# A change to a kernel

A Trainium2 kernel in Tile. Each change is traced through the code before it is run; then its result is given, and at the end why.

## The kernel

This version passes the check below. Parts that the changes do not touch are left out, as marked.

~~~python
from contextlib import ExitStack
from functools import partial
import concourse.bass as bass
import concourse.tile as tile
from concourse import mybir
from concourse.ap import dram_disjoint_views
from concourse.masks import make_identity
from concourse._compat import with_exitstack
F32 = mybir.dt.float32
I32 = mybir.dt.int32
BF16 = mybir.dt.bfloat16
U32 = mybir.dt.uint32
AF = mybir.ActivationFunctionType
ALU = mybir.AluOpType
AX = mybir.AxisListType
PSUM = bass.MemoryType.PSUM
P = 128
BIG = 3.0e38
LN_EPS = 1e-5
ATTN_EPS = 1.1920928955078125e-07
@with_exitstack
def macaron_kernel(
# ... lines 23 to 34 left out
    ws2: bass.AP,
    ws3: bass.AP,
    bs2: bass.AP,
    bcol: bass.AP,
    out: bass.AP,
):
    nc = tc.nc
    B, N, D = x.shape
    E = wexp.shape[1]
    WROW = wexp.shape[2]
    HD = 16
    H = D // HD
    NT = N // P
    NC = D // P
    NS = ws1.shape[1] // P
    TB = 512
    TPB = TB // P
    NB = N // TB
    NG = 4
    EPG = E // NG
    T = B * N
    K = 2
    RB = 256
    NR = RB // P
    NBLK = (K * T) // RB + E - 1
    CAP = T + RB
    DR = D + 8
    SKIP = 1 << 24
    HT = TPB
    VL = 8
    N1 = ((T - N) * K - E * (RB - 1)) // RB // VL * VL
    NBH = -(-max(N1, NBLK - N1 + 1) // VL) * VL
    MB = T // RB
    USUAL = (K * T) // RB + E // 2 + 2
    GC = P // HT
    const = ctx.enter_context(tc.tile_pool(name="const", bufs=1))
    wp = ctx.enter_context(tc.tile_pool(name="weights", bufs=1))
    xpool = ctx.enter_context(tc.tile_pool(name="xres", bufs=4))
    big = ctx.enter_context(tc.tile_pool(name="big", bufs=3))
    mid = ctx.enter_context(tc.tile_pool(name="mid", bufs=3))
    rp = ctx.enter_context(tc.tile_pool(name="route", bufs=1))
    ps_h = ctx.enter_context(tc.tile_pool(name="ps_h", bufs=2, space=PSUM))
    ps_y = ctx.enter_context(tc.tile_pool(name="ps_y", bufs=2, space=PSUM))
    ps_m = ctx.enter_context(tc.tile_pool(name="ps_m", bufs=2, space=PSUM))
    x_v = x.rearrange("b (p j) d -> b p j d", p=P)
    out_v = out.rearrange("b (p j) d -> b p j d", p=P)
    xs_d = tc.dram_tile([E * CAP + RB, DR], F32, name="xs_d")
    xs_views = dram_disjoint_views(xs_d, B * NT * K + E + 2)
    ys_d = tc.dram_tile([K * T, D], F32, name="ys_d")
    ys_views = dram_disjoint_views(ys_d, NBLK * NR)
    ys_v = ys_d.rearrange("(k b p j) d -> k b p j d", k=K, b=B, p=P)
    xk_d = [tc.dram_tile([P, NT, D], F32, name=f"xk_{b}") for b in range(B)]
    xt_d = [tc.dram_tile([NB, P, NC, TB], F32, name=f"xt_{b}") for b in range(B)]
    def load_x(b, src, pieces=1):
        xt = xpool.tile([P, NT, D], F32, tag="x", name=f"x_{b}")
        n = NT // pieces
        for i in range(pieces):
            nc.sync.dma_start(
                out=xt[:, i * n : (i + 1) * n, :], in_=src[:, i * n : (i + 1) * n, :]
            )
        return xt
    xs = {0: load_x(0, x_v[0], 4)}
    ws1_sb = wp.tile([P, NC, NS * P], F32, name="ws1_sb")
    ws3_sb = wp.tile([P, NC, NS * P], F32, name="ws3_sb")
    ws2_sb = wp.tile([P, NS, D], F32, name="ws2_sb")
    nc.sync.dma_start(out=ws1_sb[:], in_=ws1.rearrange("(c p) i -> p c i", p=P))
    nc.sync.dma_start(out=ws3_sb[:], in_=ws3.rearrange("(c p) i -> p c i", p=P))
    gwT = wp.tile([P, NC, GC], F32, name="gwT")
    nc.vector.memset(gwT[:], 0.0)
    nc.sync.dma_start(out=gwT[:, :, 0:E], in_=gate_wT.rearrange("(c p) e -> p c e", p=P))
    bc = const.tile([P, 2 * NS], F32, name="bc")
# ... lines 106 to 108 left out
    gb = const.tile([P, E], F32, name="gb")
    nc.sync.dma_start(out=gb[:], in_=gate_b.partition_broadcast(P))
    hb2 = const.tile([P, D], F32, name="hb2")
    nc.sync.dma_start(out=hb2[:], in_=bs2.partition_broadcast(P))
    nc.vector.tensor_scalar(hb2[:], hb2[:], 0.5, None, ALU.mult)
    bpj = const.tile([P, D], F32, name="bpj")
    nc.sync.dma_start(out=bpj[:], in_=b_proj.partition_broadcast(P))
    wall = wp.tile([P, E, WROW], F32, name="wall")
    wqk_sb = wp.tile([P, NC, 2 * D], F32, name="wqk_sb")
    wv_sb = wp.tile([P, NC, D], F32, name="wv_sb")
    wproj_sb = wp.tile([P, NC, D], F32, name="wproj_sb")
    def load_late_weights():
        for g in range(4):
            es = slice(g * E // 4, (g + 1) * E // 4)
            nc.sync.dma_start(out=wall[:, es, :], in_=wexp[:, es, :])
        nc.sync.dma_start(out=wqk_sb[:], in_=w_qkT.rearrange("(c p) f -> p c f", p=P))
        nc.sync.dma_start(out=wv_sb[:], in_=w_v.rearrange("(c p) f -> p c f", p=P))
        nc.sync.dma_start(out=wproj_sb[:], in_=w_projT.rearrange("(c p) f -> p c f", p=P))
    ident = const.tile([P, P], F32, name="ident")
    make_identity(nc, ident[:])
    eps_ln = const.tile([P, 1], F32, name="eps_ln")
    nc.gpsimd.memset(eps_ln[:], LN_EPS)
    early = rp.tile([P, 1], F32, tag="rstd", name="early", bufs=2)
    nc.scalar.activation(early[:], eps_ln[:], AF.Sqrt)
    def ramp(n, first, step, name):
        t = const.tile([P, n], F32, name=name)
        nc.gpsimd.iota(
            t[:], pattern=[[step, n]], base=first, channel_multiplier=0,
            allow_small_or_imprecise_dtypes=True,
        )
        return t
    rev = ramp(E, E, -1, "rev")
    eoff = ramp(E, 0, CAP, "eoff")
    iblk = ramp(NBH, 0, 1, "iblk")
    gm1 = ramp(NG, -1, 1, "gm1")
    before = const.tile([P, NG, NG], F32, name="before")
# ... lines 145 to 149 left out
    headmask = const.tile([P, P // HD, HD], F32, name="headmask")
# ... lines 151 to 160 left out
    ones = const.tile([P, P], F32, name="ones")
    nc.gpsimd.memset(ones[:], 1.0)
    ones_c = const.tile([P, P], BF16, name="ones_c")
    nc.gpsimd.memset(ones_c[:], 1.0)
    nlow = const.tile([P, P], BF16, name="nlow")
# ... lines 166 to 168 left out
        base=0, channel_multiplier=1,
    )
    scanm = const.tile([P, E, NT], F32, name="scanm")
    nc.gpsimd.memset(scanm[:], 1.0)
    nc.gpsimd.memset(scanm[:, :, 0:1], 0.0)
    cwh = [const.tile([P, NT, K], F32, name=f"cwh_{b}") for b in range(B)]
    def half(tag, shape, name, dtype=F32):
        bufs = {"xn": 8, "xnT": 6, "k": 2}[tag]
        return big.tile(shape, dtype, tag=tag, name=name, bufs=bufs)
    def layernorm(xt, name, res, width, parts=1):
        n = NT // parts
        for part in range(parts):
            mv = rp.tile([P, n, 2], F32, tag="mv", name=f"mv_{name}_{part}", bufs=2)
            for t in range(n):
                st = rp.tile([P, 6], F32, tag="st", name=f"st_{name}_{part}_{t}", bufs=4)
# ... lines 184 to 187 left out
            rstd = rp.tile([P, n], F32, tag="rstd", name=f"rstd_{name}_{part}", bufs=2)
            nc.scalar.activation(rstd[:], mv[:, :, 1], AF.Sqrt, bias=eps_ln[:])
            nc.vector.reciprocal(rstd[:], rstd[:])
            nmr = rp.tile([P, n], F32, tag="nmr", name=f"nmr_{name}_{part}", bufs=2)
# ... lines 192 to 204 left out
    def transposed(xns, name, res):
        for nb, xn in enumerate(xns):
            xnT = half("xnT", [P, NC, TB], f"xnT_{name}_{nb}")
            for c in range(NC):
                pt = ps_m.tile([P, TPB, P], F32, tag="m", name=f"pt_{name}_{nb}_{c}")
                for t in range(TPB):
                    nc.tensor.transpose(
                        pt[:, t, :], xn[:, t, c * P : (c + 1) * P], ident[:]
                    )
                nc.scalar.copy(xnT[:, c, :], pt.rearrange("p t n -> p (t n)"))
            res.append(xnT)
            yield
    def tile_of(halves, c, j):
        return halves[j // HT][:, c, (j % HT) * P : (j % HT + 1) * P]
    def pick_first_max(vals, n, name, oh):
        mx = rp.tile([P, NT], F32, tag="mx", name=f"mx_{name}")
# ... lines 221 to 231 left out
    def new_base(which):
        base = rp.tile([P, E], F32, tag="base", name=f"base_{which}", bufs=2)
        nc.gpsimd.tensor_copy(base[:], eoff[:])
        return base
    def route(base, which, b, xns, xnT, fine=False):
        name = f"{which}_{b}"
        pgT = ps_m.tile([P, NB, P], F32, tag="m", name=f"pgT_{name}")
# ... lines 239 to 246 left out
        gT = mid.tile([P, NB, P], F32, tag="hb", name=f"gT_{name}", bufs=2)
        nc.scalar.copy(gT[:], pgT[:])
        yield
        pgs = ps_m.tile([P, NT, GC], F32, tag="m", name=f"pg_{name}")
# ... lines 251 to 256 left out
        sm = rp.tile([P, NT], F32, tag="sm", name=f"sm_{name}")
        pr = rp.tile([P, NT, E], F32, tag="pr", name=f"pr_{name}")
# ... lines 259 to 269 left out
        sc = rp.tile([P, NT, E], F32, tag="sc", name=f"sc_{name}")
# ... lines 271 to 275 left out
        hi = rp.tile([P, npair], F32, tag="hi", name=f"hi_{name}")
        lo = rp.tile([P, npair], F32, tag="lo", name=f"lo_{name}")
# ... lines 278 to 280 left out
        lv = lo.rearrange("p (g two) -> p g two", two=2)
        gs = rp.tile([P, NT, NG], F32, tag="gs", name=f"gs_{name}")
        g2 = rp.tile([P, NT * NG], F32, tag="g2", name=f"g2_{name}")
        l2 = rp.tile([P, NT * NG], F32, tag="l2", name=f"l2_{name}")
# ... lines 285 to 291 left out
        cg = rp.tile([P, NT, NG, NG], F32, tag="cum", name=f"cg_{name}")
# ... lines 293 to 299 left out
        won = rp.tile([P, NT, NG], F32, tag="won", name=f"won_{name}")
        lost = rp.tile([P, NT, NG], F32, tag="lost", name=f"lost_{name}")
# ... lines 302 to 314 left out
        oh = rp.tile([P, NT, K, E], F32, tag="oh", name=f"oh_{name}")
        rest = rp.tile([P, NT, E], F32, tag="sel", name=f"rest_{name}")
# ... lines 317 to 320 left out
        sel = rp.tile([P, E, NT], BF16, tag="sel", name=f"sel_{name}")
        cum = rp.tile([P, E, NT], BF16, tag="cum", name=f"cum_{name}")
# ... lines 323 to 331 left out
        pr_ = ps_m.tile([P, E * NT + E], F32, tag="m", name=f"prk_{name}")
# ... lines 333 to 344 left out
        tmp2 = rp.tile([P, NT, K, E], F32, tag="tmp", name=f"tmpw_{name}")
# ... lines 346 to 348 left out
        cw = rp.tile([P, NT, K], F32, tag="cw", name=f"cw_{name}", bufs=2)
        nc.vector.tensor_reduce(cw[:], tmp2[:], axis=AX.X, op=ALU.add)
        nc.gpsimd.tensor_scalar(cwh[b][:], cw[:], 0.5, None, ALU.mult)
        rk = rp.tile([P, E, NT], F32, tag="sc", name=f"rk_{name}")
# ... lines 353 to 357 left out
        tmp = rp.tile([P, NT, K, E], F32, tag="tmp", name=f"tmp_{name}")
# ... lines 359 to 363 left out
        row = rp.tile([P, NT, K], F32, tag="row", name=f"row_{name}")
        nc.vector.tensor_reduce(row[:], tmp[:], axis=AX.X, op=ALU.add)
        rowi = rp.tile([P, NT, K], I32, tag="rowi", name=f"rowi_{name}", bufs=2)
        nc.vector.tensor_copy(rowi[:], row[:])
        yield
        for k in range(K):
            for nb in range(NB):
                xn = xns[nb]
                nc.gpsimd.iota(
                    xn[:, :, D:DR], pattern=[[1, HT], [0, DR - D]],
                    base=k * T + b * N + nb * HT, channel_multiplier=NT,
                    allow_small_or_imprecise_dtypes=True,
                )
                for t in range(HT):
                    j = nb * HT + t
                    v = xs_views[(b * NT + j) * K + k]
                    nc.gpsimd.indirect_dma_start(
                        out=v[:, :],
                        out_offset=bass.IndirectOffsetOnAxis(
                            ap=rowi[:, j, k : k + 1], axis=0
                        ),
                        in_=xn[:, t, :], in_offset=None,
                    )
                    if fine:
                        yield
                if not fine:
                    yield
    def counts(base, name):
        cnt = rp.tile([1, E], F32, tag="cnt", name=f"cnt_{name}", bufs=2)
        nc.vector.tensor_tensor(cnt[:], base[0:1, :], eoff[0:1, :], ALU.subtract)
        nc.vector.tensor_scalar(cnt[:], cnt[:], 1.0 / RB, None, ALU.mult)
        return cnt
    def whole(cnt, name, op):
        more = half("xn", [1, E, MB], f"more_{name}")
        nc.vector.tensor_tensor(
            more[:], cnt[:].unsqueeze(2).to_broadcast([1, E, MB]),
            iblk[0:1, 0:MB].unsqueeze(1).to_broadcast([1, E, MB]), op,
        )
        nblk = rp.tile([1, E], F32, tag="nb", name=f"nb_{name}")
        nc.vector.tensor_reduce(nblk[:], more[:], axis=AX.X, op=ALU.add)
        return nblk
    def listed(nblk, off, name, res):
        end = rp.tile([1, E], F32, tag="end", name=f"end_{name}")
        nc.vector.tensor_tensor_scan(end[:], ones[0:1, 0:E], nblk[:], 0.0, ALU.mult, ALU.add)
        after = half("xn", [1, NBH, E], f"after_{name}", BF16)
        nc.vector.tensor_tensor(
            after[:], iblk[0:1, :].unsqueeze(2).to_broadcast([1, NBH, E]),
            end[:].unsqueeze(1).to_broadcast([1, NBH, E]), ALU.is_ge,
        )
        ev = rp.tile([1, NBH], F32, tag="ev", name=f"ev_{name}")
        rv = rp.tile([1, NBH], F32, tag="rv", name=f"rv_{name}")
        ok = rp.tile([1, NBH], F32, tag="ok", name=f"ok_{name}")
        nc.vector.tensor_reduce(ev[:], after[:], axis=AX.X, op=ALU.add)
        yield
        step = nblk
        if off is not None:
            step = rp.tile([1, E], F32, tag="step", name=f"step_{name}")
            nc.vector.tensor_tensor(step[:], nblk[:], off[:], ALU.add)
            nc.vector.tensor_tensor(
                step[:, 0 : E - 1], step[:, 0 : E - 1], off[:, 1:E], ALU.subtract
            )
        nc.vector.tensor_tensor(
            after[:], after[:], step[:].unsqueeze(1).to_broadcast([1, NBH, E]), ALU.mult
        )
        nc.vector.tensor_reduce(rv[:], after[:], axis=AX.X, op=ALU.add)
        yield
        nc.vector.tensor_scalar(ok[:], ev[:], float(E), float(RB), ALU.is_lt, ALU.mult)
        nc.vector.tensor_tensor(rv[:], iblk[0:1, :], rv[:], ALU.subtract)
        if off is not None:
            nc.vector.tensor_tensor(
                rv[:], rv[:], off[:, 0:1].to_broadcast([1, NBH]), ALU.add
            )
        nc.vector.tensor_tensor(rv[:], rv[:], ok[:], ALU.mult)
        nc.vector.scalar_tensor_tensor(rv[:], ev[:], float(CAP), rv[:], ALU.mult, ALU.add)
        if off is not None:
            nc.vector.tensor_copy(rv[:, NBLK - N1 : NBLK - N1 + 1], end[:, E - 1 : E])
        rmap = rp.tile([1, NBH], I32, tag="rmap", name=f"rmap_{name}", bufs=2)
        nc.vector.tensor_copy(rmap[:], rv[:])
        nc.vector.tensor_scalar(ev[:], ev[:], float(E - 1), None, ALU.min)
        emap = rp.tile([1, NBH], I32, tag="emap", name=f"emap_{name}", bufs=2)
        nc.vector.tensor_copy(emap[:], ev[:])
        res.append((emap, rmap))
        yield
    def first_map(base, which):
        name = f"{which}a"
        cnt = counts(base, name)
        nc.vector.tensor_scalar(cnt[:], cnt[:], -1.0, None, ALU.add)
        nblk = whole(cnt, name, ALU.is_ge)
        maps = []
        for _ in listed(nblk, None, name, maps):
            pass
        end = rp.tile([1, E], F32, tag="done", name=f"done_{name}", bufs=2)
        nc.vector.tensor_tensor_scan(end[:], ones[0:1, 0:E], nblk[:], 0.0, ALU.mult, ALU.add)
        nc.vector.tensor_tensor(end[:], end[:], nblk[:], ALU.subtract)
        nc.vector.tensor_scalar(end[:], end[:], -1.0, float(N1), ALU.mult, ALU.add)
        nc.vector.tensor_scalar(end[:], end[:], 0.0, None, ALU.max)
        nc.vector.tensor_tensor(end[:], end[:], nblk[:], ALU.min)
        fill = half("xn", [P, NR, DR], f"fill_{which}")
        nc.gpsimd.memset(fill[:], 0.0)
        nc.gpsimd.memset(fill[:, :, D : D + 1], float(SKIP))
        return maps, end, fill
    def second_map(base, which, maps, done):
        name = f"{which}b"
        last = rp.tile([1, E], I32, tag="last", name=f"last_{which}")
        nc.vector.tensor_copy(last[:], base[0:1, :])
        nblk = whole(counts(base, name), name, ALU.is_gt)
        nc.vector.tensor_tensor(nblk[:], nblk[:], done[:], ALU.subtract)
        yield last
        yield from listed(nblk, done, name, maps)
    def fill_up(last, fill):
        v = xs_views[B * NT * K + E]
        nc.sync.dma_start(
            out=v[E * CAP : E * CAP + RB, :].rearrange("(p s) d -> p s d", s=NR), in_=fill[:]
        )
        for e in range(E):
            if e % VL == 0:
                _, lv = nc.values_load_multi_w_load_instructions(
                    last[0:1, e : e + VL], engines=[mybir.EngineType.SP],
                    min_val=0, max_val=E * CAP - RB,
                    skip_runtime_bounds_check_because="counts of rows are at most all tokens",
                )
            v = xs_views[B * NT * K + e]
            nc.sync.dma_start(
                out=v[bass.ds(lv[e % VL], RB), :].rearrange("(p s) d -> p s d", s=NR),
                in_=fill[:],
            )
            if e % 2:
                yield
    def behind(routing, base, which, maps, done, fill):
        for _ in range(7):
            next(routing)
            yield
        other = second_map(base, which, maps, done)
        last = next(other)
        yield
        fills = fill_up(last, fill)
        live = True
        while live:
            live = False
            for g in (routing, routing, other, fills):
                if next(g, StopIteration) is not StopIteration:
                    live = True
                    yield
    def blocks(maps, which, steps, between):
        ENG = mybir.EngineType
        W2 = 2 * NC * P + 2
        evals, rvals = {}, {}
        xg, b2c, wc, at, xgT, hh = {}, {}, {}, {}, {}, {}
        def values(g):
            if g * VL >= NBLK:
                return
            emap, rmap = maps[g * VL >= N1]
            o = g * VL % N1
            _, rvals[g] = nc.values_load_multi_w_load_instructions(
                rmap[0:1, o : o + VL], engines=[ENG.SP],
                min_val=0, max_val=E * CAP,
                skip_runtime_bounds_check_because="the lists hold such values only",
            )
            _, evals[g] = nc.values_load_multi_w_load_instructions(
                emap[0:1, o : o + VL], engines=[ENG.SP, ENG.DVE, ENG.PE],
                min_val=0, max_val=E - 1,
                skip_runtime_bounds_check_because="the lists hold such values only",
            )
        def rows(i):
            xg[i] = mid.tile([P, NR, DR], F32, tag="u1", name=f"xg_{which}_{i}", bufs=4)
            src = xs_views[B * NT * K + E + 1] if 0 < i < N1 else xs_d
            nc.sync.dma_start(
                out=xg[i][:],
                in_=src[bass.ds(rvals[i // VL][i % VL], RB), :].rearrange(
                    "(p s) d -> p s d", s=NR
                ),
            )
        def bias(i):
            b2c[i] = mid.tile([P, D], F32, tag="b2c", name=f"b2c_{which}_{i}", bufs=4)
            nc.sync.dma_start(
                out=b2c[i][:],
                in_=be2[bass.ds(evals[i // VL][i % VL], 1), :].to_broadcast([P, D]),
            )
        def weights(i):
            wc[i] = big.tile([P, W2], F32, tag="wc", name=f"wc_{which}_{i}", bufs=3)
            nc.vector.tensor_copy(
                wc[i][:].unsqueeze(1), wall[:, bass.ds(evals[i // VL][i % VL], 1), 0:W2]
            )
        def transpose(i):
            pt = ps_m.tile([P, NC, RB], F32, tag="m", name=f"pxg_{which}_{i}")
            for s in range(NR):
                for c in range(NC):
                    nc.tensor.transpose(
                        pt[:, c, s * P : (s + 1) * P], xg[i][:, s, c * P : (c + 1) * P],
                        ident[:],
                    )
            xgT[i] = mid.tile([P, NC, RB], F32, tag="u2", name=f"xgT_{which}_{i}", bufs=3)
            nc.scalar.copy(xgT[i][:], pt[:])
            at[i] = mid.tile([P, NR, 1], I32, tag="at", name=f"at_{which}_{i}", bufs=6)
            nc.vector.tensor_copy(at[i][:], xg[i][:, :, D : D + 1])
            xg.pop(i)
        def first(i):
            p1 = ps_h.tile([P, RB], F32, tag="p1", name=f"q1_{which}_{i}")
            p3 = ps_h.tile([P, RB], F32, tag="p3", name=f"q3_{which}_{i}")
            w, t = wc.pop(i), xgT.pop(i)
            for pt_, o in ((p1, 0), (p3, NC * P)):
                for c in range(NC):
                    nc.tensor.matmul(
                        pt_[:], w[:, o + c * P : o + (c + 1) * P], t[:, c, :],
                        start=(c == 0), stop=(c == NC - 1),
                    )
            h = mid.tile([P, RB], F32, tag="hb", name=f"hb_{which}_{i}", bufs=2)
            nc.scalar.activation(h[:], p1[:], AF.Silu, bias=w[:, W2 - 2 : W2 - 1])
            nc.vector.scalar_tensor_tensor(
                h[:], p3[:], w[:, W2 - 1 : W2], h[:], ALU.add, ALU.mult
            )
            hh[i] = h
        def second(i):
            py = ps_y.tile([P, NR, D], F32, tag="y", name=f"qy_{which}_{i}")
            yo = mid.tile([P, NR, D], F32, tag="u3", name=f"yo_{which}_{i}", bufs=4)
            h, a, b2 = hh.pop(i), at.pop(i), b2c.pop(i)
            w2 = wall[:, bass.ds(evals[i // VL][i % VL], 1), W2 : W2 + D]
            for s in range(NR):
                nc.tensor.matmul(
                    py[:, s : s + 1, :], h[:, s * P : (s + 1) * P], w2, start=True, stop=True
                )
            nc.vector.tensor_tensor(
                yo[:], py[:], b2[:].unsqueeze(1).to_broadcast([P, NR, D]), ALU.add
            )
            for s in range(NR):
                nc.gpsimd.indirect_dma_start(
                    out=ys_views[i * NR + s][:, :],
                    out_offset=bass.IndirectOffsetOnAxis(ap=a[:, s, 0:1], axis=0),
                    in_=yo[:, s, :], in_offset=None,
                    bounds_check=K * T - 1, oob_is_err=False,
                )
        AHEAD = 4
        BIAS = 2
        def pipeline(lo, hi):
            if lo % VL:
                values(lo // VL)
            for i in range(lo, lo + AHEAD):
                if i % VL == 0:
                    values(i // VL)
                rows(i)
                if i < lo + BIAS:
                    bias(i)
            weights(lo)
            weights(lo + 1)
            transpose(lo)
            for i in range(lo, hi + 1):
                n = i + AHEAD
                if n < hi:
                    if n % VL == 0:
                        values(n // VL)
                    rows(n)
                if i + BIAS < hi:
                    bias(i + BIAS)
                if i + 2 < hi:
                    weights(i + 2)
                if i + 1 < hi:
                    transpose(i + 1)
                if i < hi:
                    first(i)
                if i > lo:
                    second(i - 1)
                if lo == 0:
                    next(steps, None)
                    for act in between.get(i, ()):
                        act()
        with tc.manual_schedule():
            pipeline(0, USUAL)
            _, (mv,) = nc.values_load_multi_w_load_instructions(
                maps[1][1][0:1, NBLK - N1 : NBLK - N1 + 1],
                engines=[ENG.SP, ENG.DVE, ENG.PE, ENG.Activation, ENG.Pool],
                min_val=0, max_val=NBLK - N1,
                skip_runtime_bounds_check_because="there are at most so many blocks",
            )
            with tc.If(mv > USUAL - N1):
                pipeline(USUAL, NBLK)
    def shared_units(xt, xnT, name):
        for nb in range(NB):
            nc.vector.tensor_tensor(
                xt[:, nb * HT : (nb + 1) * HT, :], xt[:, nb * HT : (nb + 1) * HT, :],
                hb2[:].unsqueeze(1).to_broadcast([P, HT, D]), ALU.add,
            )
            hs = []
            for s in range(NS):
                p1 = ps_h.tile([P, TB], F32, tag="p1", name=f"p1_{name}_{nb}_{s}")
                p3 = ps_h.tile([P, TB], F32, tag="p3", name=f"p3_{name}_{nb}_{s}")
                for pt, w in ((p1, ws1_sb), (p3, ws3_sb)):
                    for c in range(NC):
                        nc.tensor.matmul(
                            pt[:], w[:, c, s * P : (s + 1) * P], xnT[nb][:, c, :],
                            start=(c == 0), stop=(c == NC - 1),
                        )
                h = mid.tile([P, TB], F32, tag="u2", name=f"hs_{name}_{nb}_{s}", bufs=3)
                nc.scalar.activation(h[:], p1[:], AF.Silu, bias=bc[:, s : s + 1])
                nc.vector.scalar_tensor_tensor(
                    h[:], p3[:], bc[:, NS + s : NS + s + 1], h[:], ALU.add, ALU.mult
                )
                hs.append(h)
                yield
            for t0 in range(0, TPB, 2):
                py = ps_y.tile([P, 2, D], F32, tag="y", name=f"py_{name}_{nb}_{t0}")
                for t in (t0, t0 + 1):
                    for s in range(NS):
                        nc.tensor.matmul(
                            py[:, t - t0, :], hs[s][:, t * P : (t + 1) * P], ws2_sb[:, s, :],
                            start=(s == 0), stop=(s == NS - 1),
                        )
                j = nb * TPB + t0
                nc.vector.scalar_tensor_tensor(
                    xt[:, j : j + 2, :], py[:], 0.5, xt[:, j : j + 2, :], ALU.mult, ALU.add
                )
                yield
    def combine(which, b, xt):
        for j in range(0, NT, 2):
            for k in range(K):
                y = mid.tile([P, 2, D], F32, tag="u1", name=f"y_{which}_{b}_{j}_{k}", bufs=4)
                nc.sync.dma_start(out=y[:], in_=ys_v[k, b, :, j : j + 2, :])
                for t in range(2):
                    nc.vector.scalar_tensor_tensor(
                        xt[:, j + t, :], y[:, t, :], cwh[b][:, j + t, k : k + 1],
                        xt[:, j + t, :], ALU.mult, ALU.add,
                    )
            yield
    def attention(b, xt, axn, axnT):
        kh, qh = [], []
        ks = mid.tile([P, NB, D], F32, tag="u3", name=f"ks_{b}", bufs=4)
        pgs = [
            ps_h.tile([P, D], F32, tag="p3", name=f"pgs_{b}_{c}") for c in range(NC)
# ... lines 691 to 694 left out
        for j in range(NT):
# ... lines 696 to 699 left out
            pk = ps_h.tile([P, 2, D], F32, tag="p1", name=f"pk_{b}_{j}")
# ... lines 701 to 717 left out
        pks = ps_y.tile([P, D], F32, tag="y", name=f"pks_{b}")
# ... lines 719 to 722 left out
        ksb = mid.tile([P, D], F32, tag="b2c", name=f"ksb_{b}", bufs=4)
        nc.scalar.copy(ksb[:], pks[:])
        gs = big.tile([P, NC, D], F32, tag="wc", name=f"gsum_{b}", bufs=3)
# ... lines 726 to 729 left out
        for nb in range(NB):
            den = rp.tile([P, HT, H], F32, tag="den", name=f"den_{b}_{nb}", bufs=1)
# ... lines 732 to 745 left out
        cm = mid.tile([P, NC, P], F32, tag="hb", name=f"cm_{b}", bufs=2)
        for c2 in range(NC):
            pcx = ps_h.tile([P, P], F32, tag="p3", name=f"pcx_{b}_{c2}")
# ... lines 749 to 754 left out
        mm = big.tile([P, NC, D], F32, tag="wc", name=f"mm_{b}", bufs=3)
        for c2 in range(NC):
            pm = ps_y.tile([P, D], F32, tag="y", name=f"pm_{b}_{c2}")
# ... lines 758 to 761 left out
        for j in range(0, NT, 2):
            pp = ps_y.tile([P, 2, D], F32, tag="y", name=f"pp_{b}_{j}")
# ... lines 764 to 771 left out
    def part(gen, n):
        for _ in range(n):
            next(gen, None)
            yield
    def run(*gens):
        live = [g for g in gens if g is not None]
        while live:
            for g in list(live):
                if next(g, StopIteration) is StopIteration:
                    live.remove(g)
    xns, xnTs = {}, {}
    def normed(which, b):
        xns[b], xnTs[b] = [], []
        parts = NT // 2 if (which, b) == (0, 0) else 1
        yield from layernorm(xs[b], f"f{which}_{b}", xns[b], DR, parts)
        yield from transposed(xns[b], f"f{which}_{b}", xnTs[b])
    LATE = 3
    base = new_base(0)
    for r in range(B + 1):
# ... lines 791 to 794 left out
        s = r - 2
        routing = None
        if r >= 1:
            routing = route(base, 0, r - 1, xns.pop(r - 1), xnTs[r - 1], r == B)
        if r == B:
            maps, done, fill = first_map(base, 0)
            steps = behind(routing, base, 0, maps, done, fill)
        if r == B - 1:
            run(routing)
        run(
            normed(0, r) if r < B else None,
            routing if r < B else part(routing, 2),
            shared_units(xs[s], xnTs.pop(s), f"s0_{s}") if s >= 0 else None,
        )
        if 0 <= s < B - LATE:
            nc.sync.dma_start(out=xk_d[s][:], in_=xs.pop(s)[:])
    tc.no_sync_barrier()
    def park(b, j):
        nc.sync.dma_start(out=xk_d[b][:, j : j + 1, :], in_=xs[b][:, j : j + 1, :])
    def fetch(b, j):
        if j == 0:
            xs[b] = xpool.tile([P, NT, D], F32, tag="x", name=f"xf_{b}")
        nc.sync.dma_start(out=xs[b][:, j : j + 1, :], in_=xk_d[b][:, j : j + 1, :])
    def by_block(first, acts):
        return {first + i: [a] for i, a in enumerate(acts)}
    moves = [partial(fetch, 0, j) for j in range(NT)]
    for b in range(B - LATE, B - 1):
        moves += [partial(park, b, j) for j in range(NT)]
    moves += [partial(fetch, 1, j) for j in range(NT)]
    blocks(maps, 0, steps, by_block(N1, moves))
    for b in range(B - LATE, B - 1):
        xs.pop(b)
    s = B - 1
    late = shared_units(xs[s], xnTs.pop(s), f"s0_{s}")
    base = new_base(1)
    axns, last = {}, []
    def begin(b):
        yield from combine(0, b, xs[b])
        axns[b] = ([], [])
        yield from layernorm(xs[b], f"a{b}", axns[b][0], D)
        yield from transposed(axns[b][0], f"a{b}", axns[b][1])
    def finish(b):
        yield from normed(1, b)
        if b < B - LATE:
            nc.sync.dma_start(out=xk_d[b][:], in_=xs.pop(b)[:])
            for nb in range(NB):
                nc.sync.dma_start(out=xt_d[b][nb], in_=xnTs[b][nb][:])
        if b == B - 1:
            last.extend(first_map(base, 1))
        routing = route(base, 1, b, xns.pop(b), xnTs[b], b == B - 1)
        if b == B - 1:
            last.append(routing)
            routing = part(routing, 2)
        yield from routing
    for r in range(B + 2):
# ... lines 850 to 859 left out
        if r == 0:
            nc.sync.dma_start(out=xk_d[B - 1][:], in_=xs.pop(B - 1)[:])
        if r == B - 2:
            xs[B - 1] = load_x(B - 1, xk_d[B - 1])
# ... lines 864 to 866 left out
    def reload(b):
        xs[b] = load_x(b, xk_d[b])
        xnTs[b] = []
        for nb in range(NB):
            xnT = half("xnT", [P, NC, TB], f"xnTr_{b}_{nb}")
            nc.sync.dma_start(out=xnT[:], in_=xt_d[b][nb])
            xnTs[b].append(xnT)
    def reload_part(b, nb, c):
        if (nb, c) == (0, 0):
            xnTs[b] = []
        if c == 0:
            xnTs[b].append(half("xnT", [P, NC, TB], f"xnTr_{b}_{nb}"))
        nc.sync.dma_start(out=xnTs[b][nb][:, c, :], in_=xt_d[b][nb][:, c, :])
    moves = [partial(fetch, 0, j) for j in range(NT)]
    moves += [partial(reload_part, 0, nb, c) for nb in range(NB) for c in range(NC)]
    maps, done, fill, routing = last
    blocks(maps, 1, behind(routing, base, 1, maps, done, fill), by_block(N1, moves))
    late = list(range(B - LATE, B))
    for b in range(B - LATE):
        if b + 1 < B - LATE:
            reload(b + 1)
        run(
            shared_units(xs[b], xnTs.pop(b), f"s1_{b}"),
            combine(1, late[0], xs[late[0]]) if late else None,
            combine(1, b, xs[b]),
        )
        for o in (late.pop(0), b) if late else (b,):
            nc.sync.dma_start(out=out_v[o], in_=xs.pop(o)[:])
_SHAPE = (8, 1024, 256)
def kernel(**inputs):
    import numpy as _np
    import concourse.bacc as _bacc
    from concourse.bass_utils import run_bass_kernel_spmd as _run
    a = {k: _np.asarray(v) for k, v in inputs.items()}
    f = lambda n: a["L0_ffn_" + n]
    E, NS = f("be1").shape[0], f("bs1").shape[0] // P
    D = f("We1").shape[1]
# ... lines 904 to 910 left out
        axis=2,
# ... lines 912 to 932 left out
    for name, v in given.items():
        v = _np.ascontiguousarray(v)
        arrays[f"in_{name}_dram"] = v
        args.append(
            nc.dram_tensor(
# ... lines 938 to 940 left out
    args.append(nc.dram_tensor("out_0_dram", _SHAPE, F32, kind="ExternalOutput").ap())
# ... lines 942 to 946 left out
~~~

## The check

Each version is built for the chip and then run in the instruction-level simulator with its race detector on. The run must end, and the outputs must be finite and agree with the reference within bounds. A version can fail by a data race, a semaphore race, a deadlock, NaN or inf, wrong values, a read of memory that it has not written, or a refusal by the build. The simulator fills memory that was never written with NaN and refuses most reads of bytes that still belong to an earlier tile. Tile gives a tile its slot at its first write; tiles of one tag take their slots in the order in which the code first writes them, while other ready work may be reordered; a deadlock over slots is found when the kernel is built.

## Change 1, to the kernel above

~~~diff
--- before.py
+++ after.py
@@ -56,16 +56,17 @@
     K = 2
     RB = 256
     NR = RB // P
-    NBLK = (K * T) // RB + E - 1
-    CAP = T + RB
+    CAP = T + P
     DR = D + 8
     SKIP = 1 << 24
     HT = TPB
     VL = 8
     N1 = ((T - N) * K - E * (RB - 1)) // RB // VL * VL
-    NBH = -(-max(N1, NBLK - N1 + 1) // VL) * VL
-    MB = T // RB
-    USUAL = (K * T) // RB + E // 2 + 2
+    N2 = -(-((K * T - E) // P + E - NR * N1) // VL) * VL
+    NBLK = N1 + N2 // NR
+    NBH = -(-max(N1, N2 + 1) // VL) * VL
+    MB = T // P
+    USUAL = (K * T) // RB + E // NR // 2 + 1
     GC = P // HT
     const = ctx.enter_context(tc.tile_pool(name="const", bufs=1))
     wp = ctx.enter_context(tc.tile_pool(name="weights", bufs=1))
@@ -388,10 +389,10 @@
                         yield
                 if not fine:
                     yield
-    def counts(base, name):
+    def counts(base, name, unit):
         cnt = rp.tile([1, E], F32, tag="cnt", name=f"cnt_{name}", bufs=2)
         nc.vector.tensor_tensor(cnt[:], base[0:1, :], eoff[0:1, :], ALU.subtract)
-        nc.vector.tensor_scalar(cnt[:], cnt[:], 1.0 / RB, None, ALU.mult)
+        nc.vector.tensor_scalar(cnt[:], cnt[:], 1.0 / unit, None, ALU.mult)
         return cnt
     def whole(cnt, name, op):
         more = half("xn", [1, E, MB], f"more_{name}")
@@ -402,7 +403,7 @@
         nblk = rp.tile([1, E], F32, tag="nb", name=f"nb_{name}")
         nc.vector.tensor_reduce(nblk[:], more[:], axis=AX.X, op=ALU.add)
         return nblk
-    def listed(nblk, off, name, res):
+    def listed(nblk, off, name, res, unit):
         end = rp.tile([1, E], F32, tag="end", name=f"end_{name}")
         nc.vector.tensor_tensor_scan(end[:], ones[0:1, 0:E], nblk[:], 0.0, ALU.mult, ALU.add)
         after = half("xn", [1, NBH, E], f"after_{name}", BF16)
@@ -410,10 +411,9 @@
             after[:], iblk[0:1, :].unsqueeze(2).to_broadcast([1, NBH, E]),
             end[:].unsqueeze(1).to_broadcast([1, NBH, E]), ALU.is_ge,
         )
-        ev = rp.tile([1, NBH], F32, tag="ev", name=f"ev_{name}")
-        rv = rp.tile([1, NBH], F32, tag="rv", name=f"rv_{name}")
-        ok = rp.tile([1, NBH], F32, tag="ok", name=f"ok_{name}")
-        nc.vector.tensor_reduce(ev[:], after[:], axis=AX.X, op=ALU.add)
+        lists = half("xn", [1, 3, NBH], f"lists_{name}")
+        ev, rv, ok = (lists[:, i, :] for i in range(3))
+        nc.vector.tensor_reduce(ev, after[:], axis=AX.X, op=ALU.add)
         yield
         step = nblk
         if off is not None:
@@ -425,32 +425,32 @@
         nc.vector.tensor_tensor(
             after[:], after[:], step[:].unsqueeze(1).to_broadcast([1, NBH, E]), ALU.mult
         )
-        nc.vector.tensor_reduce(rv[:], after[:], axis=AX.X, op=ALU.add)
-        yield
-        nc.vector.tensor_scalar(ok[:], ev[:], float(E), float(RB), ALU.is_lt, ALU.mult)
-        nc.vector.tensor_tensor(rv[:], iblk[0:1, :], rv[:], ALU.subtract)
+        nc.vector.tensor_reduce(rv, after[:], axis=AX.X, op=ALU.add)
+        yield
+        nc.vector.tensor_scalar(ok, ev, float(E), float(unit), ALU.is_lt, ALU.mult)
+        nc.vector.tensor_tensor(rv, iblk[0:1, :], rv, ALU.subtract)
         if off is not None:
             nc.vector.tensor_tensor(
-                rv[:], rv[:], off[:, 0:1].to_broadcast([1, NBH]), ALU.add
-            )
-        nc.vector.tensor_tensor(rv[:], rv[:], ok[:], ALU.mult)
-        nc.vector.scalar_tensor_tensor(rv[:], ev[:], float(CAP), rv[:], ALU.mult, ALU.add)
+                rv, rv, off[:, 0:1].to_broadcast([1, NBH]), ALU.add
+            )
+        nc.vector.tensor_tensor(rv, rv, ok, ALU.mult)
+        nc.vector.scalar_tensor_tensor(rv, ev, float(CAP), rv, ALU.mult, ALU.add)
         if off is not None:
-            nc.vector.tensor_copy(rv[:, NBLK - N1 : NBLK - N1 + 1], end[:, E - 1 : E])
+            nc.vector.tensor_copy(rv[:, N2 : N2 + 1], end[:, E - 1 : E])
         rmap = rp.tile([1, NBH], I32, tag="rmap", name=f"rmap_{name}", bufs=2)
-        nc.vector.tensor_copy(rmap[:], rv[:])
-        nc.vector.tensor_scalar(ev[:], ev[:], float(E - 1), None, ALU.min)
+        nc.vector.tensor_copy(rmap[:], rv)
+        nc.vector.tensor_scalar(ev, ev, float(E - 1), None, ALU.min)
         emap = rp.tile([1, NBH], I32, tag="emap", name=f"emap_{name}", bufs=2)
-        nc.vector.tensor_copy(emap[:], ev[:])
+        nc.vector.tensor_copy(emap[:], ev)
         res.append((emap, rmap))
         yield
     def first_map(base, which):
         name = f"{which}a"
-        cnt = counts(base, name)
+        cnt = counts(base, name, RB)
         nc.vector.tensor_scalar(cnt[:], cnt[:], -1.0, None, ALU.add)
         nblk = whole(cnt, name, ALU.is_ge)
         maps = []
-        for _ in listed(nblk, None, name, maps):
+        for _ in listed(nblk, None, name, maps, RB):
             pass
         end = rp.tile([1, E], F32, tag="done", name=f"done_{name}", bufs=2)
         nc.vector.tensor_tensor_scan(end[:], ones[0:1, 0:E], nblk[:], 0.0, ALU.mult, ALU.add)
@@ -458,35 +458,31 @@
         nc.vector.tensor_scalar(end[:], end[:], -1.0, float(N1), ALU.mult, ALU.add)
         nc.vector.tensor_scalar(end[:], end[:], 0.0, None, ALU.max)
         nc.vector.tensor_tensor(end[:], end[:], nblk[:], ALU.min)
-        fill = half("xn", [P, NR, DR], f"fill_{which}")
+        nc.vector.tensor_scalar(end[:], end[:], float(NR), None, ALU.mult)
+        fill = half("xn", [P, DR], f"fill_{which}")
         nc.gpsimd.memset(fill[:], 0.0)
-        nc.gpsimd.memset(fill[:, :, D : D + 1], float(SKIP))
+        nc.gpsimd.memset(fill[:, D : D + 1], float(SKIP))
         return maps, end, fill
     def second_map(base, which, maps, done):
         name = f"{which}b"
         last = rp.tile([1, E], I32, tag="last", name=f"last_{which}")
         nc.vector.tensor_copy(last[:], base[0:1, :])
-        nblk = whole(counts(base, name), name, ALU.is_gt)
+        nblk = whole(counts(base, name, P), name, ALU.is_gt)
         nc.vector.tensor_tensor(nblk[:], nblk[:], done[:], ALU.subtract)
         yield last
-        yield from listed(nblk, done, name, maps)
+        yield from listed(nblk, done, name, maps, P)
     def fill_up(last, fill):
         v = xs_views[B * NT * K + E]
-        nc.sync.dma_start(
-            out=v[E * CAP : E * CAP + RB, :].rearrange("(p s) d -> p s d", s=NR), in_=fill[:]
-        )
+        nc.sync.dma_start(out=v[E * CAP : E * CAP + P, :], in_=fill[:])
         for e in range(E):
             if e % VL == 0:
                 _, lv = nc.values_load_multi_w_load_instructions(
                     last[0:1, e : e + VL], engines=[mybir.EngineType.SP],
-                    min_val=0, max_val=E * CAP - RB,
+                    min_val=0, max_val=E * CAP - P,
                     skip_runtime_bounds_check_because="counts of rows are at most all tokens",
                 )
             v = xs_views[B * NT * K + e]
-            nc.sync.dma_start(
-                out=v[bass.ds(lv[e % VL], RB), :].rearrange("(p s) d -> p s d", s=NR),
-                in_=fill[:],
-            )
+            nc.sync.dma_start(out=v[bass.ds(lv[e % VL], P), :], in_=fill[:])
             if e % 2:
                 yield
     def behind(routing, base, which, maps, done, fill):
@@ -509,41 +505,57 @@
         W2 = 2 * NC * P + 2
         evals, rvals = {}, {}
         xg, b2c, wc, at, xgT, hh = {}, {}, {}, {}, {}, {}
-        def values(g):
-            if g * VL >= NBLK:
-                return
-            emap, rmap = maps[g * VL >= N1]
-            o = g * VL % N1
-            _, rvals[g] = nc.values_load_multi_w_load_instructions(
+        def values(i):
+            n, lst = (NR, 1) if i >= N1 else (1, 0)
+            emap, rmap = maps[lst]
+            o = (i - lst * N1) * n // VL * VL
+            _, rl = nc.values_load_multi_w_load_instructions(
                 rmap[0:1, o : o + VL], engines=[ENG.SP],
                 min_val=0, max_val=E * CAP,
                 skip_runtime_bounds_check_because="the lists hold such values only",
             )
-            _, evals[g] = nc.values_load_multi_w_load_instructions(
+            _, el = nc.values_load_multi_w_load_instructions(
                 emap[0:1, o : o + VL], engines=[ENG.SP, ENG.DVE, ENG.PE],
                 min_val=0, max_val=E - 1,
                 skip_runtime_bounds_check_because="the lists hold such values only",
             )
+            b0 = lst * N1 + o // n
+            for k in range(VL // n):
+                rvals[b0 + k] = rl[k * n : (k + 1) * n]
+                evals[b0 + k] = el[k * n : (k + 1) * n]
+        def begins(i):
+            return i % VL == 0 if i < N1 else (i - N1) % (VL // NR) == 0
         def rows(i):
             xg[i] = mid.tile([P, NR, DR], F32, tag="u1", name=f"xg_{which}_{i}", bufs=4)
-            src = xs_views[B * NT * K + E + 1] if 0 < i < N1 else xs_d
-            nc.sync.dma_start(
-                out=xg[i][:],
-                in_=src[bass.ds(rvals[i // VL][i % VL], RB), :].rearrange(
-                    "(p s) d -> p s d", s=NR
-                ),
-            )
+            if i < N1:
+                src = xs_views[B * NT * K + E + 1] if i else xs_d
+                nc.sync.dma_start(
+                    out=xg[i][:],
+                    in_=src[bass.ds(rvals[i][0], RB), :].rearrange("(p s) d -> p s d", s=NR),
+                )
+                return
+            for s in range(NR):
+                nc.sync.dma_start(
+                    out=xg[i][:, s, :], in_=xs_d[bass.ds(rvals[i][s], P), :]
+                )
         def bias(i):
-            b2c[i] = mid.tile([P, D], F32, tag="b2c", name=f"b2c_{which}_{i}", bufs=4)
-            nc.sync.dma_start(
-                out=b2c[i][:],
-                in_=be2[bass.ds(evals[i // VL][i % VL], 1), :].to_broadcast([P, D]),
-            )
+            if i < N1:
+                b2c[i] = mid.tile([P, 1, D], F32, tag="b2c", name=f"b2c_{which}_{i}", bufs=4)
+            else:
+                b2c[i] = half("xn", [P, NR, D], f"b2c_{which}_{i}")
+            for s, e in enumerate(evals[i]):
+                nc.sync.dma_start(
+                    out=b2c[i][:, s, :], in_=be2[bass.ds(e, 1), :].to_broadcast([P, D])
+                )
         def weights(i):
-            wc[i] = big.tile([P, W2], F32, tag="wc", name=f"wc_{which}_{i}", bufs=3)
-            nc.vector.tensor_copy(
-                wc[i][:].unsqueeze(1), wall[:, bass.ds(evals[i // VL][i % VL], 1), 0:W2]
-            )
+            if i < N1:
+                wc[i] = big.tile([P, 1, W2], F32, tag="wc", name=f"wc_{which}_{i}", bufs=3)
+            else:
+                wc[i] = half("xn", [P, NR, W2], f"wc_{which}_{i}")
+            for s, e in enumerate(evals[i]):
+                nc.vector.tensor_copy(
+                    wc[i][:, s : s + 1, :], wall[:, bass.ds(e, 1), 0:W2]
+                )
         def transpose(i):
             pt = ps_m.tile([P, NC, RB], F32, tag="m", name=f"pxg_{which}_{i}")
             for s in range(NR):
@@ -561,29 +573,34 @@
             p1 = ps_h.tile([P, RB], F32, tag="p1", name=f"q1_{which}_{i}")
             p3 = ps_h.tile([P, RB], F32, tag="p3", name=f"q3_{which}_{i}")
             w, t = wc.pop(i), xgT.pop(i)
+            n = RB // len(evals[i])
+            parts = [(s, slice(s * n, (s + 1) * n)) for s in range(RB // n)]
             for pt_, o in ((p1, 0), (p3, NC * P)):
-                for c in range(NC):
-                    nc.tensor.matmul(
-                        pt_[:], w[:, o + c * P : o + (c + 1) * P], t[:, c, :],
-                        start=(c == 0), stop=(c == NC - 1),
-                    )
+                for s, cs in parts:
+                    for c in range(NC):
+                        nc.tensor.matmul(
+                            pt_[:, cs], w[:, s, o + c * P : o + (c + 1) * P], t[:, c, cs],
+                            start=(c == 0), stop=(c == NC - 1),
+                        )
             h = mid.tile([P, RB], F32, tag="hb", name=f"hb_{which}_{i}", bufs=2)
-            nc.scalar.activation(h[:], p1[:], AF.Silu, bias=w[:, W2 - 2 : W2 - 1])
-            nc.vector.scalar_tensor_tensor(
-                h[:], p3[:], w[:, W2 - 1 : W2], h[:], ALU.add, ALU.mult
-            )
+            for s, cs in parts:
+                nc.scalar.activation(h[:, cs], p1[:, cs], AF.Silu, bias=w[:, s, W2 - 2 : W2 - 1])
+                nc.vector.scalar_tensor_tensor(
+                    h[:, cs], p3[:, cs], w[:, s, W2 - 1 : W2], h[:, cs], ALU.add, ALU.mult
+                )
             hh[i] = h
         def second(i):
             py = ps_y.tile([P, NR, D], F32, tag="y", name=f"qy_{which}_{i}")
             yo = mid.tile([P, NR, D], F32, tag="u3", name=f"yo_{which}_{i}", bufs=4)
             h, a, b2 = hh.pop(i), at.pop(i), b2c.pop(i)
-            w2 = wall[:, bass.ds(evals[i // VL][i % VL], 1), W2 : W2 + D]
+            w2s = [wall[:, bass.ds(e, 1), W2 : W2 + D] for e in evals[i]]
             for s in range(NR):
                 nc.tensor.matmul(
-                    py[:, s : s + 1, :], h[:, s * P : (s + 1) * P], w2, start=True, stop=True
+                    py[:, s : s + 1, :], h[:, s * P : (s + 1) * P], w2s[s % len(w2s)],
+                    start=True, stop=True,
                 )
             nc.vector.tensor_tensor(
-                yo[:], py[:], b2[:].unsqueeze(1).to_broadcast([P, NR, D]), ALU.add
+                yo[:], py[:], b2[:].to_broadcast([P, NR, D]) if i < N1 else b2[:], ALU.add
             )
             for s in range(NR):
                 nc.gpsimd.indirect_dma_start(
@@ -595,11 +612,11 @@
         AHEAD = 4
         BIAS = 2
         def pipeline(lo, hi):
-            if lo % VL:
-                values(lo // VL)
-            for i in range(lo, lo + AHEAD):
-                if i % VL == 0:
-                    values(i // VL)
+            if not begins(lo):
+                values(lo)
+            for i in range(lo, min(lo + AHEAD, hi)):
+                if begins(i):
+                    values(i)
                 rows(i)
                 if i < lo + BIAS:
                     bias(i)
@@ -609,8 +626,8 @@
             for i in range(lo, hi + 1):
                 n = i + AHEAD
                 if n < hi:
-                    if n % VL == 0:
-                        values(n // VL)
+                    if begins(n):
+                        values(n)
                     rows(n)
                 if i + BIAS < hi:
                     bias(i + BIAS)
@@ -629,12 +646,12 @@
         with tc.manual_schedule():
             pipeline(0, USUAL)
             _, (mv,) = nc.values_load_multi_w_load_instructions(
-                maps[1][1][0:1, NBLK - N1 : NBLK - N1 + 1],
+                maps[1][1][0:1, N2 : N2 + 1],
                 engines=[ENG.SP, ENG.DVE, ENG.PE, ENG.Activation, ENG.Pool],
-                min_val=0, max_val=NBLK - N1,
-                skip_runtime_bounds_check_because="there are at most so many blocks",
-            )
-            with tc.If(mv > USUAL - N1):
+                min_val=0, max_val=N2,
+                skip_runtime_bounds_check_because="there are at most so many half blocks",
+            )
+            with tc.If(mv > (USUAL - N1) * NR):
                 pipeline(USUAL, NBLK)
     def shared_units(xt, xnT, name):
         for nb in range(NB):
~~~

### Trace

1. The diff in order, by place.
 - Constants: `CAP`, `N2`, `NBLK`, `NBH`, `MB` and `USUAL` are redefined. They size `xs_d`, `ys_views`, `iblk` and the block loops.
 - `counts`, `listed`: gain a `unit`. `ev`, `rv`, `ok` move from three `route` tags into one `lists` tile of tag "xn".
 - `first_map`: scales `end` by NR; `fill` becomes [P, DR].
 - `second_map`, `fill_up`: work in units of P rows.
 - `values`, `begins`, `rows`, `bias`, `weights`: from block N1 on, a block carries two experts; `b2c` and `wc` then use tag "xn".
 - `first`, `second`: loop over halves (banks p1, p3, y).
 - `pipeline`: uses `begins`, clips the first loop, and its bounds come from the new `USUAL`.
 - The `If` reads column N2 of `rmap` and compares with `(USUAL - N1) * NR`.

2. Numbers. `_SHAPE` gives B=8, N=1024, D=256, so NT=8, NC=2, NB=2, T=8192, NR=2. E is not printed as a number. `lv = lo.rearrange("p (g two) -> p g two", two=2)` feeds per-group tiles of NT*NG columns, two pairs per group, so a group holds 4 experts and E = 16. With E = 32, `wall` at 770 columns would take 98,560 bytes. With four x tiles (32 KiB), eight xn (33 KiB), six xnT (24 KiB) and the other pools that exceeds 208 KiB, so 16 agrees. N1 = (14336 - 4080)//256 = 40. Old: NBLK 79, USUAL 64+8+2 = 74. New: N2 = 127+16-80 = 63, rounded to 64; NBLK = 72; NBH = 72; MB = 64; USUAL = 64+4+1 = 69; CAP = 8320.

3. Do the lists hold everything? Half blocks total at most (16384-16)//128+16 = 143; 80 are done in the first list, leaving 63, within 64. `iblk[0:1, 0:MB]` needs 64 of 72 columns. Column N2 = 64 exists, and the value loads cover only 0..63. The BF16 `after` is multiplied by a `step` whose size is at most 64, exact in BF16. Within an expert the offset comes to i - start_e + off_e, now in units of 128 on both sides because `end` was multiplied by NR. These numbers close it.

4. Do the fills and reads stay inside `xs_d`? The highest `last` is 15*8320+8192 = 132992 = E*CAP - P, the given maximum, and its 128 rows end at E*CAP. Skip entries read rows E*CAP..E*CAP+127, which `v[E * CAP : E * CAP + P, :]` writes. The last part-filled half block reads at most 127 rows past the count, inside the 128 filled.

5. Registers and groups: `values(40)` takes o=0, b0=40 and fills 40..43; 44 begins the next group. In `pipeline(69, 72)`, 29 % 4 = 1, so `values(69)` loads o=56, b0=68, and covers 68..71. `min(lo + AHEAD, hi)` stops at 71. All indices exist. `maps[1]` is appended in the third segment of `listed`, before i=36 where `values(40)` runs, provided the behind generator keeps its yields; the diff keeps them all.

6. Tag "xn": slots hold 4*264*4 = 4224 bytes. `wc` needs 2*514*4 = 4112, `more` 16*64*4 = 4096, `lists` 864, so the slot does not grow. Live in the second half: b2c of i-1..i+2 and wc of i..i+2, seven of eight. While `second_map` runs: two xn, fill, more, after, lists, six of eight. Slots come from those free, so nothing waits on a later release.

7. PSUM halves: in `first`, half 0 runs c=0, c=1 and ends before half 1 starts. The second `start` clears bits over the bank, and the Trainium skill's PSUM page says only bits, not data, are cleared, so half 0 keeps its finished sums. ScalarE reads p1 and VectorE reads p3, different banks. The VectorE operand from PSUM is one per instruction. Legal. In `second`, `py` is as before, with `w2s[s % len(w2s)]`.

8. What else hangs on `USUAL`? The loop `for i in range(lo, hi + 1)` also drives side work: `if lo == 0:` then `next(steps, None)` and `for act in between.get(i, ()): act()`. Question: do all acts still run with hi = 69?
 For layer 0, `by_block(N1, moves)` puts act m at key 40+m. `moves` holds 8 of `fetch(0, j)`, then `range(B - LATE, B - 1)` = 5, 6 gives 16 of `park`, then 8 of `fetch(1, j)`: 32 acts, keys 40..71.
 Before: i ran 0..74, so key 71 was reached.
 Now: i runs 0..69. Trip 40 does fetch(0,0); trip 48 does park(5,0); trip 64 does fetch(1,0), making the tile; trip 69 does fetch(1,5). Keys 70 and 71, which are fetch(1,6) and fetch(1,7), have no trip.
 Could the `If` part do them? `pipeline(USUAL, NBLK)` has lo = 69, so `if lo == 0` is false, and it visits them for no act. No other line calls `moves`.

9. Who then writes `xs[1][:, 6:8, :]`? The tile is created in `fetch(1, 0)` with name xf_1, and each fetch writes only `[:, j : j + 1, :]`. Columns 0..5 are written. `begin(b)` for b=1 runs `combine(0, b, xs[b])`, which at j=6 reads `xt[:, j + t, :]` as an operand of `scalar_tensor_tensor` for t=0, 1. Those bytes, 2 KiB per partition, were last written for the earlier tile in that slot. Lines 850 to 859 are left out, but the printed `reload` is used only after layer 1, and the printed `load_x` in the loop is for B-1 only. Nothing printed fills the gap first.

10. Layer 1: its moves number 8+4 = 12, keys 40..51, all within 69. Only layer 0 loses acts.

11. Weighing: lists, fills, slots, PSUM groups and register groups hold. The lost fetches depend on no schedule and no data: fetches 6 and 7 of batch 1 never issue, and the combine of batch 1 after the first block loop reads bytes that still belong to another tile. The forecast is a refused read there; NaN or wrong values would follow only if the read were let through.

Verdict before the run: it reads memory that it has not written, or goes out of bounds (chance of passing: 4 in 100).

### Result

The version read memory that it had not written, or went out of bounds.

~~~text
RuntimeError: Attempt to read data for sbuf tensor xf_1_5460 (id: 882) accessed memory that's potentially conflicting with
  - x_5_1026 (line 90, id: 194)
~~~

## Trying a fix

Steps 8 and 9 found it: `xf_1_5460` (id 882) is their part-written tile, and `x_5_1026` (id 194, line 90) its slot's earlier holder. All 32 acts need trips no later than 69. Starting inside `by_block` keeps their order and one per trip, and guards layer 1 too.

~~~diff
--- before.py
+++ after.py
@@ -834,4 +834,5 @@
         nc.sync.dma_start(out=xs[b][:, j : j + 1, :], in_=xk_d[b][:, j : j + 1, :])
     def by_block(first, acts):
+        first = min(first, USUAL + 1 - len(acts))
         return {first + i: [a] for i, a in enumerate(acts)}
     moves = [partial(fetch, 0, j) for j in range(NT)]
~~~

Layer 0 now starts at min(40, 69 + 1 - 32) = 38, so its keys are 38 to 69 and `fetch(1, 7)` runs on the last trip. Layer 1 stays at 40. Parks of batch 5 still end eight trips before `xf_1` is first written, and no tile is added. The earlier start adds little risk; the unreached second layer, with its "xn" slots and half blocks, may still hide a fault. Chance of passing: 85 in 100.

The patched version passed the check.

By the count of keys all 32 layer-0 acts now issue, and the run shows that the outputs, which depend on both layers, agree with the reference in the simulator; the patched version was not run on a chip. The patch cures the fault. It gives up the start at block 40 in layer 0: all 32 acts come two trips earlier, so two fetches now run before trip 40. The forecast's "end eight trips before" is off by one: the last park of batch 5 is on trip 53, `xf_1` begins on 62, nine trips later.

## Why change 1 failed

The deciding rule is that a slot's bytes stay the earlier tile's until the new tile writes them, whichever rows the slot's first write covered. It comes from the stated check. Before the change the lines were protected only by 74 ≥ 71: the trips outlasted the last key, and nothing in `by_block` tied the two. A chip would be harmed: the code omits two loads, so stale rows of batch 5 would enter batch 1 (not run).

The trace in hindsight. The forecast was right. Step 8 decided it: it asked what else hangs on `USUAL` and compared trips with keys. Step 9 carried that to two unwritten rows, and the result confirms the tile; the earlier owner is named by the message only, since the step spoke just of an earlier tile. Step 9 leans on left-out lines around `begin` for the first reader, and the message does not name that reader. Step 2's E = 16 is inferred, since neither E nor the lines using `lv` are printed. The patched version's pass with the same lists fits the closures of steps 3 to 7, in the simulator only.

To carry over. When a change lowers a loop bound, as `USUAL` here, list every side action keyed to that loop's trips and check that the largest key is still reached.
